# A change to a kernel

A Trainium2 kernel in raw Bass. Each change is traced through the code before it is run; then its result is given, and at the end why.

## The inputs

From the reference program:

~~~python
kernel_name = 'mk_seq_postln_d2_jaxref_r8_af72a7'
~~~

The reference program's inputs, by name, type and shape:

~~~text
L0_attn_x: float32 [2, 1024, 256]
L0_attn_Wq: float32 [256, 256]
L0_attn_bq: float32 [256]
L0_attn_Wk: float32 [256, 64]
L0_attn_bk: float32 [64]
L0_attn_Wv: float32 [256, 64]
L0_attn_bv: float32 [64]
L0_attn_Wo: float32 [256, 256]
L0_attn_bo: float32 [256]
L0_attn_alpha: float32 [16]
L0_ffn_weight: float32 [256, 256]
L0_ffn_bias: float32 [256]
L1_attn_Wq: float32 [256, 256]
L1_attn_bq: float32 [256]
L1_attn_Wk: float32 [256, 256]
L1_attn_bk: float32 [256]
L1_attn_Wv: float32 [256, 256]
L1_attn_bv: float32 [256]
L1_attn_Wo: float32 [256, 256]
L1_attn_bo: float32 [256]
L1_ffn_gate_w: float32 [8, 256]
L1_ffn_wg: float32 [8, 256, 128]
L1_ffn_wu: float32 [8, 256, 128]
L1_ffn_wd: float32 [8, 128, 256]
L1_ffn_sg: float32 [256, 256]
L1_ffn_su: float32 [256, 256]
L1_ffn_sd: float32 [256, 256]
~~~

## The kernel

This version passes the check below. Parts that the changes do not touch are left out, as marked.

~~~python
from contextlib import ExitStack
import numpy as np
import concourse.bass as bass
from concourse import mybir
F32 = mybir.dt.float32
BF16 = mybir.dt.bfloat16
I32 = mybir.dt.int32
U32 = mybir.dt.uint32
ACT = mybir.ActivationFunctionType
ALU = mybir.AluOpType
AX = mybir.AxisListType
P = 128
C = 256
T = 1024
NB = 2
TPB = T // P
CT = 4
CH = CT * P
NT = NB * TPB
NC = NT // CT
HEADS = 16
HD = 16
GH = 4
NG = HEADS // GH
NI = NB * NG
# ... lines 26 to 30 left out
PRING = 3
# ... lines 32 to 38 left out
NY = HEADS + NG
FIRST = 3
BOUND = 40.0
ONES = float(np.array([0x3F803F80], np.uint32).view(np.float32)[0])
class Count:
    def __init__(self, eng, sem, base=0):
        self.eng, self.sem, self.base, self.n = eng, sem, base, 0
# ... lines 46 to 51 left out
def build(nc, a, out):
    ctx = ExitStack()
    with ctx:
        def sb(name, shape, dt=F32):
            return ctx.enter_context(nc.sbuf_tensor(name, shape, dt))
        def sem(name):
            return ctx.enter_context(nc.semaphore(name))
        ps = ctx.enter_context(nc.psum_tensor("ps", [P, 8, 512], F32))
        ident = sb("ident", [P, P])
# ... lines 61 to 71 left out
        probs = sb("probs", [P, PRING, GH, CH])
# ... lines 73 to 83 left out
        alpha = sb("alpha", [P, NY])
# ... lines 85 to 94 left out
        norms = sb("norms", [P, NC])
        guard = sb("guard", [P, 4])
        flag = sb("flag", [P, 1], I32)
# ... lines 98 to 166 left out
        def on(engine):
            def keep(f):
                programs[engine].append(f)
                return f
            return keep
# ... lines 172 to 201 left out
        def _(sp):
            for group, copies in loads.items():
                for dst, src in copies:
                    sp.dma_start(dst, src).then_inc(s_load[group], 16)
# ... lines 206 to 213 left out
        class Norm:
# ... lines 215 to 218 left out
            def sum(self, banks, summed, c=None, w=None):
                c, w = self.c if c is None else c, self.w if w is None else w
                nc.vector.tensor_tensor(w, ps[:, banks:banks + 2, :].rearrange("p k (t n) -> p (k t) n", n=C),
                                        xres[:, bass.ds(c * CT, CT), :], ALU.add).then_inc(summed, 1)
                self.dve.wait_ge(summed, FIRST + c + 1)
# ... lines 224 to 230 left out
            def scale(self):
# ... lines 232 to 254 left out
        def mxfp4(k, x, o, rows, buffers, between=None):
# ... lines 256 to 310 left out
        class FirstChunk:
# ... lines 312 to 324 left out
            def project(self, pe, half, m=0):
                pe.wait_ge(self.s_half_y, (m + 1) * NG // 2)
                if half + m > 0:
                    pe.wait_ge(self.s_half_sum, 2 * m + half)
# ... lines 329 to 335 left out
            def sum(self, dve, m=0):
                dve.wait_ge(self.s_xb, FIRST + m + 1)
                w = (first_w, w_proj)[m]
                for half in range(2):
                    dve.wait_ge(self.s_half, 2 * m + half + 1)
                    nc.vector.tensor_tensor(w[:, 2 * half:2 * half + 2, :],
                                            ps[:, 7, :].rearrange("p (t n) -> p t n", n=C),
                                            xres[:, m * CT + 2 * half:m * CT + 2 * half + 2, :], ALU.add
                                            ).then_inc(self.s_half_sum, 1)
                dve.wait_ge(self.s_half_sum, 2 * m + 2)
                dve.sem_inc(self.s_proj, 1)
                dve.sem_inc(self.s_summed, 1)
# ... lines 348 to 360 left out
        class Gates:
# ... lines 362 to 366 left out
            def logits(self, pe, m, bank):
                for t in range(CT):
                    for kk in range(2):
                        last = nc.tensor.matmul(ps[:, bank, 8 * t:8 * t + 8], xT[:, kk, t * P:(t + 1) * P],
                                                gatew[:, kk, :], start=kk == 0, stop=kk == 1)
                last.then_inc(self.s_logit, 1)
            def exp(self, act, m):
                act.wait_ge(self.s_shift, FIRST + m + 1)
                nc.scalar.activation(small[:, 2, 0:32], small[:, 1, 0:32], ACT.Exp).then_inc(self.s_soft, 1)
            def shift(self, dve, m, bank):
# ... lines 377 to 385 left out
                lg = ps[:, bank, 0:32].rearrange("p (t e) -> p t e", t=CT)
                k.then(vec.tensor_reduce(col(0), lg, AX.X, ALU.max))
                vec.tensor_tensor(v(1), lg, wide(col(0)), ALU.subtract).then_inc(self.s_shift, 1)
            def choose(self, dve, m):
# ... lines 390 to 398 left out
                k.then(vec.tensor_reduce(col(1), v(2), AX.X, ALU.add))
                k.then(vec.reciprocal(col(1), col(1)))
                k.then(vec.tensor_tensor(v(0), v(2), wide(col(1)), ALU.mult))
# ... lines 402 to 418 left out
                vec.tensor_tensor(col(0, 1), top[:, :, 0], col(2), ALU.mult)
                vec.tensor_tensor(col(1, 1), top[:, :, 1], col(2), ALU.mult)
# ... lines 421 to 423 left out
                vec.tensor_tensor(v(0), v(0), wide(col(0, 1)), ALU.mult)
                k.then(vec.tensor_tensor(v(1), v(1), wide(col(1, 1)), ALU.mult))
# ... lines 426 to 431 left out
            def first_turn(self, pe, kk):
# ... lines 433 to 435 left out
                for t in range(CT):
                    last = nc.tensor.transpose(ps[:, 7, t * P:(t + 1) * P], xs[:, t, kk * P:(kk + 1) * P], ident[:, :])
# ... lines 438 to 451 left out
                dve.sem_inc(self.s_xT, 1)
                dve.wait_ge(self.s_unused, 1)
                self.shift(dve, 0, 7)
# ... lines 455 to 460 stand in the diff
            s_w4, s_yn = loop_sem("s_w4"), loop_sem("s_yn")
            s_w4q, s_w4t, s_w4k = sem("s_w4q"), sem("s_w4t"), sem("s_w4k")
            s_a, s_a_read, s_rot, s_kept, s_sq = sem("s_a0"), sem("s_a_read"), sem("s_rot0"), sem("s_kept"), sem("s_sq0")
# ... lines 464 to 469 left out
            A, R, S, N = 0, 2, 4, 7
            LATER = 7
            ORDER = [(m, n) for m in range(NC) for n in range(NTL + 1) if n < NTL or m < 2] + [(2, NTL), (3, NTL)]
            AT = {mn: o for o, mn in enumerate(ORDER)}
            def unit(u):
                return u // NTL, u % NTL
            def part(u, term):
                m, n = unit(u)
                t, i = (tq, n) if n < 2 else (tk0, 0)
                return t[:, term, i, m * CH:(m + 1) * CH]
            def rot(u):
                b, j = u // (NU // 2), u % (NU // 2)
                o = 2048 * b + 512 * j if j < 4 else 4096 + 2048 * b + 512 * (j - 4)
                return ops_mem[:, o:o + 512]
            @on("tensor")
            def _(pe):
                def room(m, n):
                    if AT[m, n] >= 2:
                        pe.wait_ge(s_a_read, AT[m, n] - 1)
                def projected(u):
                    m, n = unit(u)
                    room(m, n)
                    for kk in range(2):
                        last = nc.tensor.matmul(ps[:, A + AT[m, n] % 2, :], w0qkv[:, kk, n * P:(n + 1) * P],
                                                xT0[:, kk, m * CH:(m + 1) * CH], start=kk == 0, stop=kk == 1)
                    last.then_inc(s_a, 1)
                def values(m):
                    room(m, NTL)
                    for t in range(CT):
                        for kk in range(2):
                            last = nc.tensor.matmul(ps[:, A + AT[m, NTL] % 2, t * 64:(t + 1) * 64],
                                                    xT0[:, kk, m * CH + t * P:m * CH + (t + 1) * P],
                                                    w0qkv[:, kk, 3 * P:3 * P + 64], start=kk == 0, stop=kk == 1)
                    last.then_inc(s_a, 1)
                def begin(u):
                    if u >= 2:
                        pe.wait_ge(s_sq, u - 1)
                    nc.tensor.matmul(ps[:, R + u % 2, :], none[:, 0:P], none[:, :], start=True, stop=False
                                     ).then_inc(s_begun, 1)
                def rotate(u):
                    pe.wait_ge(s_a_read, AT[unit(u)] + 1)
                    nc.tensor.matmul(ps[:, R + u % 2, :], perm[:, :], u_sin[:, u % 2, :], start=False, stop=True
                                     ).then_inc(s_rot, 1)
                def lengths(u):
                    m, n = unit(u)
                    pe.wait_ge(s_sq, u + 1)
# ... lines 516 to 519 left out
                    lo, w = (8 * n, 8) if n < 2 else (HEADS, NG)
                    for t in range(CT):
                        last = nc.tensor.matmul(ps[:, N, t * NY + lo:t * NY + lo + w],
# ... lines 523 to 541 left out
                for u in range(NU + LATER + 2):
                    if u < NU:
# ... lines 544 to 547 left out
                    if 0 <= u - LATER < NU:
                        if (u - LATER) % NTL == 0:
                            factors((u - LATER) // NTL)
                        spread_factors(u - LATER)
                    if 0 <= u - 1 < NU:
# ... lines 553 to 555 left out
                    if 0 <= u - 2 < NU:
# ... lines 557 to 561 left out
                    if u == NU + 2:
# ... lines 563 to 573 left out
            @on("scalar")
            def _(act):
                def keep(u):
                    act.wait_ge(s_rot, u + 1)
                    nc.scalar.copy(rot(u), ps[:, R + u % 2, :]).then_inc(s_kept, 1)
                    if u >= 8:
                        act.wait_ge(s_n2, u - 7)
                    nc.scalar.activation(sq0[:, u % 8, :], ps[:, R + u % 2, :], ACT.Square).then_inc(s_sq, 1)
                def keep_hi(u):
                    act.wait_ge(s_qn, u + 1)
                    nc.scalar.copy(part(u, 0), ps[:, S + u % 3, :]).then_inc(s_hi, 1)
                def keep_mid(u):
                    act.wait_ge(s_rest, u + 1)
                    nc.scalar.copy(part(u, 1), rest[:, u % 2, :]).then_inc(s_mid, 1)
                for u in range(NU + LATER + 2):
                    if 0 <= u - LATER < NU and (u - LATER) % NTL == 0:
                        m = (u - LATER) // NTL
                        act.wait_ge(s_ynt, m + 1)
                        if m >= 2:
                            act.wait_ge(s_bc, NTL * (m - 1))
# ... lines 594 to 603 stand in the diff
                nc.gpsimd.memset(vstat[:, 0, :, :, HD:32], 1.0)
                nc.gpsimd.memset(vstat[:, 1, :, :, 0:HD], 1.0)
                nc.gpsimd.memset(rsum[:, :, :, :], 0.0)
                for u in range(NU):
                    pool.wait_ge(s_mid, u + 1)
                    nc.gpsimd.tensor_tensor(part(u, 2), rest[:, u % 2, :], part(u, 1), ALU.subtract).then_inc(s_lo, 1)
            @on("vector")
            def _(dve):
                vec = nc.vector
                def turned(u):
# ... lines 614 to 616 left out
                    for o, r in ((ps[:, R + u % 2, :], 0), (u_sin[:, u % 2, :], 1)):
                        last = vec.scalar_tensor_tensor(out=o, in0=ps[:, A + AT[m, n] % 2, :],
                                                        scalar=b_qk[0][:, n:n + 1],
                                                        in1=rope[:, r, m % 2 * CH:(m % 2 + 1) * CH],
                                                        op0=ALU.add, op1=ALU.mult)
                    last.then_inc(s_a_read, 1)
                def normalised(u):
                    dve.wait_ge(s_bc, u + 1)
                    dve.wait_ge(s_kept, u + 1)
                    vec.tensor_tensor(ps[:, S + u % 3, :], ps[:, S + u % 3, :], rot(u), ALU.mult).then_inc(s_qn, 1)
# ... lines 627 to 632 left out
                def values(m):
# ... lines 634 to 636 left out
                    bank = A + AT[m, NTL] % 2
                    for t in range(CT):
                        last = vec.tensor_tensor(dst[:, :, t, :],
                                                 ps[:, bank, t * 64:(t + 1) * 64].rearrange("p (g n) -> p g n", g=NG),
                                                 bias, ALU.add)
                    last.then_inc(s_a_read, 1)
                def factors(m, half):
# ... lines 644 to 646 left out
                    if half == 0:
# ... lines 648 to 656 left out
                    k.then(vec.tensor_tensor(f, f, y, ALU.mult))
                    k.then(vec.tensor_scalar(f, f, 1e-6, None, ALU.add))
                    k.then(vec.reciprocal(y, f))
                    k.then(vec.tensor_tensor(y3, y3, alpha[:, None, :].to_broadcast([P, CT, NY]), ALU.mult))
# ... lines 661 to 671 left out
                for u in range(NU + LATER + 2):
                    if u == 2:
                        loaded(dve, "w4")
                        mxfp4(Count(dve, s_w4), w4raw, w4a, 2, (quant1, quant2), lambda: turned(2)).then_inc(s_w4q, 1)
                    elif u < NU:
                        turned(u)
# ... lines 678 to 692 stand in the diff
                        factors(u // NTL - 1, 1)
                    if u == NU + 2:
                        values(2)
# ... lines 696 to 707 stand in the diff
        LAG = 2
        class Operands:
            def __init__(self, layer):
                self.layer = layer
                self.kh = KEYS_OF[layer]
                self.s_stacked = [sem(f"s_stacked{layer}_{buf}") for buf in range(2)]
                self.s_shifted = sem(f"s_shifted{layer}")
                self.s_zero, self.s_decided = sem(f"s_zero{layer}"), sem(f"s_decided{layer}")
                self.s_scores = sem(f"s_scores{layer}")
            def count(self, i):
                return 2 * NSLOT + (NSLOT if self.layer == 0 else 2 * NSLOT) + (2 if i < 2 else GH)
            def stack(self, sp, i):
                b, g, buf = i // NG, i % NG, i % 2
                toks = slice(b * T, (b + 1) * T)
# ... lines 722 to 728 stand in the diff
                                     tq[32 * g + HD * j:32 * g + HD * j + HD, Q_PARTS[n], :, toks]).then_inc(s, 16)
                    if self.layer == 0:
                        sp.dma_start(kT[n * HD:n * HD + HD, buf, 0, :],
# ... lines 732 to 736 left out
                if i < 2:
                    sp.dma_start(qT[ROWS:KDIM, buf, :, :], a["zeros"][:, 0:GH * T].rearrange("r (h n) -> r h n", h=GH)
                                 ).then_inc(s, 16)
                    sp.dma_start(kT[ROWS:KDIM, buf, :, :], a["ones"].rearrange("r (h n) -> r h n", h=GH)
                                 ).then_inc(s, 16)
                else:
                    for h in range(GH):
                        sp.dma_start(qT[ROWS:KDIM, buf, h, :], shiftT[32 * h:32 * h + 3, i, :]).then_inc(s, 16)
            def no_shift(self, sp):
                for h in range(GH):
                    sp.dma_start(shiftT[32 * h:32 * h + 3, :, :],
                                 a["zeros"].rearrange("r (i n) -> r i n", i=NI)).then_inc(self.s_zero, 16)
            def shift(self, dve, i):
                dve.wait_ge(self.s_stacked[i], 16 * self.count(i))
                for h in range(GH):
                    last = nc.vector.tensor_copy(qT[ROWS:KDIM, i, h, :], shiftT[32 * h:32 * h + 3, i, :])
                last.then_inc(self.s_shifted, 1)
# ... lines 754 to 763 stand in the diff
            s_dve = loop_sem(f"s_max_dve{layer}")
            s_pad = loop_sem(f"s_pad{layer}")
            s_padT = loop_sem(f"s_padT{layer}")
# ... lines 767 to 779 stand in the diff
                for b in range(NB):
                    for h in range(GH):
                        n = b * NSETS + h
# ... lines 783 to 785 left out
                        vec.tensor_scalar(qm, src, parity[:, h % 2:h % 2 + 1], None,
                                          ALU.mult)
                        src = tk[:, :, h // 2, b * T:(b + 1) * T] if layer else tk0[:, :, 0, b * T:(b + 1) * T]
                        vec.tensor_copy(km, src).then_inc(s_taken, 1)
                        for r in range(NR):
                            g, t = r // TPB, r % TPB
                            dve.wait_ge(s_row, FIRST + n * NR + r + 1)
                            rows = ps[:, 2 * (r % 2):2 * (r % 2) + 2, :].rearrange("p b n -> p (b n)")
                            k.then(vec.tensor_tensor(masked, rows[:, P * t:P * t + P], tri[:, :], ALU.add))
                            o = smax[:, b * NG + g, t, h:h + 1]
                            if t == 0:
                                k.then(vec.tensor_reduce(o, masked, AX.X, ALU.max))
                                dve.sem_inc(s_read, 1)
                            else:
                                vec.tensor_reduce(rowmax[:, 0:1], masked, AX.X, ALU.max)
                                k.then(vec.tensor_reduce(rowmax[:, 1:2], rows[:, 0:P * t], AX.X, ALU.max))
# ... lines 802 to 806 left out
                for i in range(NI):
# ... lines 808 to 810 left out
                    k.then(vec.tensor_scalar(pad[:, :, :, 0], m, -1.0, None, ALU.mult))
                    k.then(vec.scalar_tensor_tensor(out=padrest, in0=m, scalar=-1.0, in1=pad[:, :, :, 0],
                                                    op0=ALU.mult, op1=ALU.subtract))
# ... lines 814 to 817 left out
                dve.wait_ge(s_kept, FIRST + NI)
                for i in range(2):
                    ops.shift(dve, i)
            @on("vector")
# ... lines 822 to 851 stand in the diff
                        for h in range(GH):
                            n = b * NSETS + h
                            pe.wait_ge(s_taken, FIRST + n + 1)
                            for r in range(NR):
                                g, t = r // TPB, r % TPB
                                w = P * (t + 1)
                                rows = slice(32 * g, 32 * g + 32)
                                pe.wait_ge(s_read, FIRST + n * NR + r - 1)
                                for half in range((w + 511) // 512):
                                    for s in range(NSLOT):
                                        last = nc.tensor.matmul(
                                            ps[:, 2 * (r % 2) + half, 0:min(512, w - 512 * half)],
                                            qm[rows, Q_PARTS[s], t * P:(t + 1) * P],
                                            km[rows, K_PARTS[s], 512 * half:min(512 * half + 512, w)],
                                            start=s == 0, stop=s == NSLOT - 1)
                                last.then_inc(s_row, 1)
                    for i in range(NI):
                        pe.wait_ge(s_pad, FIRST + i + 1)
                        pe.wait_ge(s_kept, FIRST + i)
                        for t in range(TPB):
                            last = nc.tensor.transpose(ps[:, 4, :].bitcast(BF16)[:, t * P:(t + 1) * P],
                                                       pad[:, t, :, :].rearrange("p h n -> p (h n)"), identb[:, :])
                        last.then_inc(s_padT, 1)
                    pe.wait_ge(ops.s_shifted, 2)
        def attention(layer, ops, first, banks_free, buffer_free, gates=None, finish=None):
            kh = KEYS_OF[layer]
            s_vstat = sem(f"s_vstat{layer}")
            s_scores = ops.s_scores
            s_exp = sem(f"s_exp{layer}")
# ... lines 881 to 886 left out
            score_scale = 1.0 if layer == 0 else 0.25
            def av_bank(i, c):
                return 6 + c if i < NI - 2 else 6
            @on("sync")
            def _(sp):
                buffer_free(sp)
                ops.stack(sp, 0)
                sp.wait_ge(s_parts[layer], TILES[layer] * NC)
                ops.stack(sp, 1)
                ops.no_shift(sp)
                sp.wait_ge(ops.s_zero, 16 * GH)
                sp.wait_ge(ops.s_decided, 1)
                for i in range(2, NI):
                    ops.stack(sp, i)
# ... lines 901 to 908 left out
            def normalise(dve, i, c):
# ... lines 910 to 915 left out
                k.then(nc.vector.transpose(den[:, :].rearrange("p (j a r) -> p j a r", a=2, r=HD),
                                           rsum[:, buf, :, :, None].to_broadcast([P, CH // 32, 2, HD])))
                nc.vector.tensor_tensor(yT[:, i, c * CH:(c + 1) * CH], raw[:, :], den[:, :],
                                        ALU.mult).then_inc(s_y, 1)
                dve.wait_ge(s_y, 2 * i + c + 1)
            @on("vector")
            def _(dve):
                if layer == 1:
                    dve.wait_ge(s_v, 2 * NC)
                values(dve, 0)
                for i in range(NI):
                    more, last_but_one = i + 1 < NI, i == NI - 2
                    if more:
                        if last_but_one:
                            first.sum(dve)
                        take(dve, i, 0)
                        values(dve, i + 1)
                        if i == 0:
                            dve.wait_ge(ops.s_zero, 16 * GH)
# ... lines 935 to 937 left out
                    elif layer == 0:
                        def output():
                            take(dve, NI - 1, 0)
                            normalise(dve, NI - 1, 0)
                            first.sum(dve, 1)
# ... lines 943 to 952 left out
                    if last_but_one and layer == 1:
                        first.norm(dve)
            @on("tensor")
# ... lines 956 to 969 stand in the diff
                        last.then_inc(s_scores, 1)
# ... lines 971 to 977 stand in the diff
                        if i >= 1:
                            pe.wait_ge(s_taken, 2 * i + c - (1 if i < NI - 2 or (i, c) == (NI - 2, 0) else 0))
                    for h in range(GH):
                        last = nc.tensor.matmul(ps[32 * h:32 * h + 32, av_bank(i, c), lo:CH],
                                                vstat[:, i % 2, kt, h if kh == GH else 0, :],
                                                probs[:, s % PRING, h, 0:CH - lo],
                                                start=kt == 0, stop=kt == 4 * c + 3)
                    if kt == 4 * c + 3:
# ... lines 986 to 994 stand in the diff
                    pe.wait_ge(s_vstat, i + 1)
                    for s in range(LAG, NS):
                        scores(i, s)
# ... lines 998 to 1005 left out
                        if i == NI - 2 and s in FIRST_CHUNK:
# ... lines 1007 to 1011 left out
                    for s in range(LAG):
                        if more:
                            scores(i + 1, s)
                        values_product(i, NS - LAG + s)
            @on("scalar")
            def _(act):
                for i in range(NI):
                    for s, (c, kt) in enumerate(STEPS):
                        if i == 0 and s == 1 - layer:
                            act.wait_ge(s_parts[layer], TILES[layer] * NC)
                            if layer == 1:
                                act.wait_ge(s_v, 2 * NC)
                        lo = P * max(kt - 4 * c, 0)
                        back = i * NS + s - PRING
                        if back >= 0:
                            bi, bs = back // NS, back % NS
                            if bs in (3, NS - 1):
# ... lines 1029 to 1040 stand in the diff
            def _(pool):
                for i in range(NI):
                    if i == NI - 2:
                        pool.wait_ge(s_y, NI)
                        pool.wait_ge(s_vstat, NI // 2)
# ... lines 1046 to 1052 stand in the diff
                                                pattern=[[0, GH], [1, P]], channel_multiplier=-1
                                                ).then_inc(s_mask, 1)
                        if 1 <= i <= (NC if layer == 0 else 2) and d == 3:
                            if layer == 0 and i == 1:
                                loaded(pool, "x")
                                loaded(pool, "late")
                            if layer == 1 and i == 1:
                                pool.wait_ge(s_bo, 1)
# ... lines 1061 to 1067 stand in the diff
            if finish:
                def stacked(sp):
                    for buf in range(2):
                        sp.wait_ge(ops.s_stacked[buf], 16 * sum(ops.count(i) for i in range(buf, NI, 2)))
                finish(stacked)
            def bank_free(pe):
                pe.wait_ge(s_taken, 2 * NI)
            def outputs_there(pool):
                pool.wait_ge(s_y, 2 * NI)
            return bank_free, outputs_there
        def middle(first, bank_free, outputs_there):
            NTL = TILES[1]
# ... lines 1080 to 1085 left out
            s_hi, s_sq, s_rest, s_mid = sem("s_hi1"), sem("s_sq1"), sem("s_rest1"), sem("s_mid1")
            s_vps, s_nps, s_nmax = sem("s_vps"), sem("s_nps"), sem("s_nmax")
            s_bo_ps = sem("s_bo_ps")
            s_lo = s_parts[1]
            YF, A, R, B = 0, 2, 4, 6
            def part(c, n, term):
                t, i = (tq, n) if n < 2 else (tk, n - 2)
                return t[:, term, i, c * CH:(c + 1) * CH]
            @on("tensor")
            def _(pe):
                def turned_a4(c):
# ... lines 1097 to 1100 left out
                    for t in range(CT):
                        for kk in range(2):
                            last = nc.tensor.transpose(pt[:, kk * CH + t * P:kk * CH + (t + 1) * P],
                                                       a4[:, t, kk * P:(kk + 1) * P], identb[:, :])
                    last.then_inc(s_a4t, 1)
                def quantised(c):
                    pe.wait_ge(s_aT, c + 1)
                    if 0 < c < NC - 1:
                        pe.wait_ge(s_summed, FIRST + c + 2)
                    elif c == NC - 1:
# ... lines 1111 to 1121 left out
                def turned(c):
                    pe.wait_ge(s_x2, c + 1)
                    pe.wait_ge(s_aT, c + 1)
                    for t in range(CT):
                        for kk in range(2):
                            last = nc.tensor.transpose(ps[:, B + kk, t * P:(t + 1) * P],
                                                       xres[:, c * CT + t, kk * P:(kk + 1) * P], ident[:, :])
                    last.then_inc(s_xt_ps, 1)
                def values(c, half):
                    pe.wait_ge(s_xT1, c + 1)
                    if c > 0 and half == 0:
                        pe.wait_ge(s_turned, NTL * c)
                    elif c > 0:
                        pe.wait_ge(s_nmax, c)
                    for t in range(2):
                        for kk in range(2):
                            last = nc.tensor.matmul(ps[:, A + half, t * C:(t + 1) * C],
                                                    xT1[:, kk, (2 * half + t) * P:(2 * half + t + 1) * P],
                                                    w1qkv[:, kk, 512:768], start=kk == 0, stop=kk == 1)
                    last.then_inc(s_vps, 1)
                def projected(c, n):
# ... lines 1143 to 1151 left out
                    if u >= 2:
                        pe.wait_ge(s_sq, u - 1)
# ... lines 1154 to 1161 left out
                def lengths(c):
                    pe.wait_ge(s_sq, NTL * (c + 1))
# ... lines 1164 to 1191 left out
                pe.wait_ge(s_ffn_sum, FIRST + NC)
# ... lines 1193 to 1196 left out
            def _(act):
# ... lines 1198 to 1202 left out
                def norms(c):
# ... lines 1204 to 1207 left out
                def keep_hi(c, n):
                    u = NTL * c + n
                    act.wait_ge(s_rot, u + 1)
                    nc.scalar.copy(part(c, n, 0), ps[:, R + u % 2, :]).then_inc(s_hi, 1)
                    if c > 0:
                        act.wait_ge(s_nps, c)
                    nc.scalar.activation(sq1[:, n, :], ps[:, R + u % 2, :], ACT.Square).then_inc(s_sq, 1)
# ... lines 1215 to 1220 left out
                for c in range(NC):
# ... lines 1222 to 1225 left out
                    for half in range(2):
                        act.wait_ge(s_vps, 2 * c + half + 1)
                        t0 = c % 2 * CT + 2 * half
                        nc.scalar.copy(
                            vres[:, c // 2 * NG:(c // 2 + 1) * NG, t0:t0 + 2, :].rearrange("p g t n -> p t g n"),
                            ps[:, A + half, :].rearrange("p (t g n) -> p t g n", t=2, g=NG)).then_inc(s_v, 1)
                    if c + 1 < NC:
                        turned_back(c + 1)
                    keep_hi(c, 0)
                    keep_hi(c, 1)
                    keep_mid(c, 0)
                    if c + 1 < NC:
                        norms(c + 1)
                    keep_hi(c, 2)
                    keep_mid(c, 1)
                    keep_hi(c, 3)
                    keep_mid(c, 2)
                    keep_mid(c, 3)
            @on("gpsimd")
            def _(pool):
                def staged(m):
                    pool.wait_ge(s_proj, FIRST + m)
                    alone(pool)
                    nc.gpsimd.tensor_tensor(yst, y_of(m, 0), y_of(m, 1), ALU.add).then_inc(s_yst, 1)
                def with_bias(c):
                    pool.wait_ge(s_a4, FIRST + c + 1)
                    nc.gpsimd.tensor_tensor(x_of(c), x_of(c), b_ffn[:, None, :].to_broadcast([P, CT, C]),
                                            ALU.add).then_inc(s_xf, 1)
                def keep_lo(c, n):
                    u = NTL * c + n
                    pool.wait_ge(s_mid, u + 1)
                    nc.gpsimd.tensor_tensor(part(c, n, 2), rest[:, u % 2, :], part(c, n, 1), ALU.subtract
                                            ).then_inc(s_lo, 1)
                with_bias(0)
                outputs_there(pool)
                staged(2)
                for c in range(NC):
                    if c + 1 < NC:
                        with_bias(c + 1)
                    if c == 0:
                        staged(3)
                    for n in range(NTL):
                        keep_lo(c, n)
            @on("vector")
            def _(dve):
                vec = nc.vector
                def rotated(c, n):
# ... lines 1273 to 1275 left out
                    for o, r in ((ps[:, R + u % 2, :], 0), (u_sin[:, u % 2, :], 1)):
                        last = vec.scalar_tensor_tensor(out=o, in0=ps[:, A + n % 2, :], scalar=b_qk[1][:, n:n + 1],
                                                        in1=rope[:, r, c % 2 * CH:(c % 2 + 1) * CH],
                                                        op0=ALU.add, op1=ALU.mult)
                    last.then_inc(s_turned, 1)
                def less_hi(c, n):
# ... lines 1282 to 1285 left out
                    dve.wait_ge(s_sq, u + 1)
                    vec.tensor_tensor(rest[:, u % 2, :], ps[:, R + u % 2, :], part(c, n, 0), ALU.subtract
                                      ).then_inc(s_rest, 1)
                def sum_y(norm, m):
# ... lines 1290 to 1292 left out
                    norm.sum(YF, s_summed, m, w_proj)
                    norm.statistics(1, w_proj)
                def sum_ffn(norm, c):
# ... lines 1296 to 1299 left out
                    norm.sum(YF, s_ffn_sum, c)
# ... lines 1301 to 1305 left out
                for c in range(NC):
                    norm = Norm(dve, c + 2, s_dve_norm, w_ffn, 0, 2 if c + 2 < NC else 1, c=c + 1)
                    if c + 1 < NC:
                        first.quantise(dve, c + 1)
                    if c + 2 < NC:
# ... lines 1311 to 1314 left out
                    if c + 1 < NC:
                        sum_ffn(norm, c + 1)
                    rotated(c, 2)
                    less_hi(c, 1)
                    rotated(c, 3)
                    less_hi(c, 2)
# ... lines 1321 to 1331 stand in the diff
        expert_weights = {
            "first": [(wg.rearrange("p k (e n) -> p k e n", e=EXPERTS)[:, kk], a["wg"].rearrange(
                "e (k p) n -> p k e n", p=P)[:, kk]) for kk in range(2)] +
# ... lines 1335 to 1342 left out
        def load_experts(heads_split):
            @on("sync")
            def _(sp):
                heads_split(sp)
                for dst, src in expert_weights["first"]:
                    sp.dma_start(dst, src).then_inc(s_exp_w, 16)
                for dst, src in expert_weights["second"]:
                    sp.dma_start(dst, src).then_inc(s_down_w, 16)
        def tail(first, gates_of, bank_free, outputs_there, layer=1):
# ... lines 1352 to 1360 left out
            @on("sync")
            def _(sp):
                o = out.rearrange("(t p) n -> p t n", p=P)
                with sp.Fori(0, NC - 1) as c:
                    sp.wait_ge(s_o, FIRST + c + 1)
                    sp.dma_start(o[:, bass.ds(c * CT, CT), :], obuf).then_inc(s_stored, 16)
                for half in range(2):
                    sp.wait_ge(s_o, FIRST + NC + half)
                    t = NT - CT + 2 * half
                    sp.dma_start(o[:, t:t + 2, :], obuf[:, 2 * half:2 * half + 2, :]).then_inc(s_stored, 16)
                sp.wait_ge(s_stored, 16 + 16 * (NC + 1))
            @on("gpsimd")
            def _(pool):
                outputs_there(pool)
                with pool.Fori(2, NC) as m:
                    stage_y(pool, m, layer, s_proj, s_yst, s_xb)
            @on("scalar")
            def _(act):
                def stage_x(m):
                    act.wait_ge(s_norm, FIRST + m + 1)
                    act.wait_ge(s_xt_ps, FIRST + m)
                    nc.scalar.copy(xs, x_of(m)).then_inc(s_xs, 1)
                def gates(m):
                    act.wait_ge(s_xt_ps, FIRST + m + 1)
                    nc.scalar.copy(xT, ps[:, 2:4, :]).then_inc(s_xT, 1)
                    gates_of.exp(act, m)
                def body(c, before, behind):
                    for e in range(NE):
                        act.wait_ge(s_gu, FIRST + NE * c + e + 1)
                        act.wait_ge(s_mul, FIRST + NE * c + e - 1)
                        nc.scalar.activation(silu[:, e % 2, :], ps[:, 4 + 2 * (e % 2), :], ACT.Silu
                                             ).then_inc(s_silu, 1)
                        if e == (0 if before else 1):
                            act.wait_ge(s_cwt, FIRST + c + 1)
                            nc.scalar.copy(cwT, ps[0:32, 3, 0:256].bitcast(BF16)).then_inc(s_cwT, 1)
                        if behind and e == 8:
                            stage_x(c + 1)
                    if behind:
                        gates(c + 1)
                chunks(act, body)
            @on("tensor")
            def _(pe):
# ... lines 1403 to 1407 left out
                def turn_x(m):
                    pe.wait_ge(s_xs, FIRST + m + 1)
                    pe.wait_ge(s_h, FIRST + NE * m - (NE - EXPERTS))
                    for t in range(CT):
                        for kk in range(2):
                            last = nc.tensor.transpose(ps[:, 2 + kk, t * P:(t + 1) * P],
                                                       xs[:, t, kk * P:(kk + 1) * P], ident[:, :])
# ... lines 1415 to 1468 left out
            def _(dve):
                vec = nc.vector
                def expert(c, e):
# ... lines 1472 to 1478 left out
                    if e < EXPERTS:
                        dve.wait_ge(s_sel, FIRST + EXPERTS * c + e + 1)
                        vec.tensor_tensor(hT[:, e, :], hT[:, e, :], ps[:, 2 + e % 2, :], ALU.mult).then_inc(s_h, 1)
# ... lines 1482 to 1516 left out
                for half in range(2):
                    tiles = range(2 * half, 2 * half + 2)
                    dve.wait_ge(s_last, half + 1)
# ... lines 1520 to 1522 left out
                    dve.wait_ge(s_last_sum, half + 1)
                    end = Norm(dve, NC - 1 + half, s_dve_end, w_end, 1, 1, tiles)
                    end.stats()
                    dve.wait_ge(s_stored, 16 * NC)
                    end.apply(obuf).then_inc(s_o, 1)
        first = [FirstChunk(layer) for layer in range(2)]
        banks_free = head()
# ... lines 1530 to 1532 left out
        banks_free, buffer_free = middle(first[0], *last_item)
        @on("sync")
        def _(sp):
            sp.wait_ge(first[0].s_proj, FIRST + NC)
            sp.dma_start(wo[:, :, :], a["wo1"].rearrange("g p n -> p g n")).then_inc(s_wo1, 16)
# ... lines 1538 to 1636 left out
~~~

## The check

Each version is built for the chip and then run in the instruction-level simulator with its race detector on. The run must end, and the outputs must be finite and agree with the reference within bounds. A version can fail by a data race, a semaphore race, a deadlock, NaN or inf, wrong values, a read of memory that it has not written, or a refusal by the build. The simulator fills memory that was never written with NaN and refuses most reads of bytes that still belong to an earlier tile.

## Change 1, to the kernel above

~~~diff
--- before.py
+++ after.py
@@ -455,6 +455,12 @@
         s_parts = [sem(f"s_parts{layer}") for layer in range(2)]
         s_v, s_bo = sem("s_v1"), sem("s_bo")
         YN_COUNT, YN_HALF = 18, 11
+        s_longest, s_flag = ([sem(f"{name}{layer}") for layer in range(2)] for name in ("s_longest", "s_flag"))
+        def decide(dve):
+            nc.vector.tensor_reduce(guard[:, 0:1], alpha[:, 0:HEADS], AX.X, ALU.max, apply_absolute_value=True
+                                    ).then_inc(s_longest[0], 1)
+            dve.wait_ge(s_longest[0], 1)
+            nc.vector.tensor_scalar(flag[:, :], guard[:, 0:1], BOUND, None, ALU.is_gt).then_inc(s_flag[0], 1)
         def head():
             NTL = TILES[0]
             NU = NTL * NC
@@ -594,10 +600,10 @@
                         nc.scalar.copy(ynT[:, m % 2, :], ps[0:3 * NY, N, 256:512].bitcast(BF16)).then_inc(s_ynk, 1)
                     if 0 <= u - 1 < NU:
                         keep(u - 1)
+                    if 0 <= u - LATER < NU:
+                        keep_hi(u - LATER)
                     if 0 <= u - LATER - 1 < NU:
                         keep_mid(u - LATER - 1)
-                    if 0 <= u - LATER < NU:
-                        keep_hi(u - LATER)
                 loaded(act, "late")
             @on("gpsimd")
             def _(pool):
@@ -678,15 +684,16 @@
                     if u < 2 * NTL and u % NTL == NTL - 1:
                         if u < NTL:
                             loaded(dve, "head")
+                            decide(dve)
                         values(u // NTL)
                     if u == 5:
                         dve.wait_ge(s_w4t, 1)
                         vec.tensor_copy(wq4[:, :, :], ps[:, S, 0:256].bitcast(BF16).rearrange("p (k n) -> p k n", k=2)
                                         ).then_inc(s_w4k, 1)
+                    if 0 <= u - LATER < NU:
+                        normalised(u - LATER)
                     if 0 <= u - LATER - 1 < NU:
                         less_hi(u - LATER - 1)
-                    if 0 <= u - LATER < NU:
-                        normalised(u - LATER)
                     if u % NTL == 1 and 1 <= u // NTL <= NC:
                         factors(u // NTL - 1, 0)
                     if u % NTL == 2 and 1 <= u // NTL <= NC:
@@ -696,12 +703,21 @@
                         values(3)
                 loaded(dve, "late")
             def banks_free(pe):
+                pe.wait_ge(s_a_read, len(ORDER))
+                pe.wait_ge(s_sq, NU)
+                yield
                 pe.wait_ge(s_rest, NU)
-                pe.wait_ge(s_a_read, len(ORDER))
+                yield
             return banks_free
         STEPS = [(c, kt) for c in range(2) for kt in range(4 * c + 4)]
         NS = len(STEPS)
         DIAG = [n for n, (c, kt) in enumerate(STEPS) if kt >= 4 * c]
+        def width(s):
+            c, kt = STEPS[s]
+            return CH - P * max(kt - 4 * c, 0)
+        TOGETHER = [GH if 2 * width(s) <= CH else 2 for s in range(NS)]
+        EXPS = [sum(GH // n for n in TOGETHER[:s]) for s in range(NS + 1)]
+        NEXP = EXPS[NS]
         FIRST_CHUNK = (2, 4)
         FIRST_GATES = (8, 9, 11)
         SECOND_CHUNK = (5, 7)
@@ -722,7 +738,7 @@
                 s = self.s_stacked[buf]
                 sp.wait_ge(s_parts[self.layer], TILES[self.layer] * 2 * (b + 1))
                 if i >= 2:
-                    sp.wait_ge(self.s_scores, 2 * NS * (i - 1))
+                    sp.wait_ge(self.s_scores, NEXP * (i - 1))
                 for n in range(NSLOT):
                     for j in range(2):
                         sp.dma_start(qT[n * HD:n * HD + HD, buf, j::2, :],
@@ -754,10 +770,8 @@
             def there(self, pe, i):
                 pe.wait_ge(self.s_stacked[i % 2], 16 * sum(self.count(n) for n in range(i % 2, i + 1, 2)))
         def maxima(layer, ops):
-            s_longest = sem(f"s_longest{layer}")
             if layer == 1:
                 s_over, s_guard = sem("s_over"), sem("s_guard")
-            s_flag = sem(f"s_flag{layer}")
             s_row = loop_sem(f"s_row{layer}")
             s_read = loop_sem(f"s_row_read{layer}")
             s_taken = loop_sem(f"s_row_taken{layer}")
@@ -767,13 +781,6 @@
             s_kept = loop_sem(f"s_pad_kept{layer}")
             NR = NG * TPB
             NSETS = GH
-            if layer == 1:
-                @on("gpsimd")
-                def _(pool):
-                    pool.wait_ge(s_longest, 3)
-                    nc.gpsimd.partition_all_reduce(guard[:, 2:4], guard[:, 0:2], P,
-                                                   bass.bass_isa.ReduceOp.max).then_inc(s_over, 1)
-                    pool.wait_ge(s_over, 1)
             def fill(dve):
                 vec = nc.vector
                 dve.wait_ge(ops.s_zero, 16 * GH)
@@ -822,30 +829,26 @@
             def _(dve):
                 vec = nc.vector
                 if layer == 1:
-                    vec.memset(guard[:, 0:2], 0.0).then_inc(s_longest, 1)
-                    dve.wait_ge(s_longest, 1)
-                    for half in range(2):
-                        rows = slice(64 * half, 64 * half + 64)
-                        vec.tensor_reduce(guard[rows, half:half + 1], norms[rows, :], AX.X, ALU.max
-                                          ).then_inc(s_longest, 1)
                     dve.wait_ge(s_over, 1)
-                    vec.tensor_tensor(guard[:, 0:1], guard[:, 2:3], guard[:, 3:4], ALU.mult).then_inc(s_guard, 1)
+                    vec.tensor_reduce(guard[0:1, 2:4], ps[0:1, 7, 0:P].rearrange("p (h n) -> p h n", h=2), AX.X, ALU.max
+                                      ).then_inc(s_guard, 1)
                     dve.wait_ge(s_guard, 1)
-                    vec.tensor_scalar(flag[:, :], guard[:, 0:1], (4.0 * BOUND) ** 2, None,
-                                      ALU.is_gt).then_inc(s_flag, 1)
-                else:
-                    vec.tensor_reduce(guard[:, 0:1], alpha[:, 0:HEADS], AX.X, ALU.max,
-                                      apply_absolute_value=True).then_inc(s_longest, 1)
-                    dve.wait_ge(s_longest, 1)
-                    vec.tensor_scalar(flag[:, :], guard[:, 0:1], BOUND, None, ALU.is_gt).then_inc(s_flag, 1)
-                dve.wait_ge(s_flag, 1)
+                    vec.tensor_tensor(guard[0:1, 1:2], guard[0:1, 2:3], guard[0:1, 3:4], ALU.mult).then_inc(s_guard, 1)
+                    dve.wait_ge(s_guard, 2)
+                    vec.tensor_scalar(flag[0:1, :], guard[0:1, 1:2], (4.0 * BOUND) ** 2, None,
+                                      ALU.is_gt).then_inc(s_flag[1], 1)
+                dve.wait_ge(s_flag[layer], 1)
                 large = dve.value_load(flag[0:1, 0:1], min_val=0, max_val=1)
                 with dve.If(large > 0):
                     fill(dve)
                 dve.sem_inc(ops.s_decided, 1)
             @on("tensor")
             def _(pe):
-                pe.wait_ge(s_flag, 1)
+                if layer == 1:
+                    pe.wait_ge(s_longest[1], 1)
+                    nc.tensor.matmul(ps[0:1, 7, 0:P], guard[:, 0:1], ident[:, :], start=True, stop=True
+                                     ).then_inc(s_over, 1)
+                pe.wait_ge(s_flag[layer], 1)
                 large = pe.value_load(flag[0:1, 0:1], min_val=0, max_val=1)
                 with pe.If(large > 0):
                     for b in range(NB):
@@ -956,14 +959,16 @@
             def _(pe):
                 def scores(i, s):
                     c, kt = STEPS[s]
-                    lo = P * max(kt - 4 * c, 0)
+                    lo = CH - width(s)
                     buf = i % 2
-                    for pair in range(2):
-                        n = 2 * s + pair
-                        if i * 2 * NS + n >= 3:
-                            pe.wait_ge(s_exp, i * 2 * NS + n - 2)
-                        for h in (2 * pair, 2 * pair + 1):
-                            last = nc.tensor.matmul(ps[:, 2 * (n % 3) + h % 2, 0:CH - lo],
+                    for j in range(GH // TOGETHER[s]):
+                        n = i * NEXP + EXPS[s] + j
+                        if n >= 3:
+                            pe.wait_ge(s_exp, n - 2)
+                        for h in range(TOGETHER[s] * j, TOGETHER[s] * (j + 1)):
+                            o = h % 2 * (CH - lo) if TOGETHER[s] == GH else 0
+                            bank = 2 * (n % 3) + (h // 2 if TOGETHER[s] == GH else h % 2)
+                            last = nc.tensor.matmul(ps[:, bank, o:o + CH - lo],
                                                     kT[0:KDIM, buf, h if kh == GH else 0, kt * P:(kt + 1) * P],
                                                     qT[0:KDIM, buf, h, c * CH + lo:(c + 1) * CH],
                                                     start=True, stop=True)
@@ -971,7 +976,7 @@
                 def values_product(i, s):
                     c, kt = STEPS[s]
                     lo = P * max(kt - 4 * c, 0)
-                    pe.wait_ge(s_exp, i * 2 * NS + 2 * s + 2)
+                    pe.wait_ge(s_exp, i * NEXP + EXPS[s + 1])
                     if s in DIAG:
                         pe.wait_ge(s_mask, i * len(DIAG) + DIAG.index(s) + 1)
                     if kt == 0:
@@ -986,9 +991,11 @@
                         last.then_inc(s_out_ps, 1)
                     else:
                         last.then_inc(s_av, 1)
-                banks_free(pe)
+                free = banks_free(pe)
+                next(free)
                 ops.there(pe, 0)
                 scores(0, 0)
+                next(free)
                 scores(0, 1)
                 for i in range(NI):
                     more = i + 1 < NI
@@ -1029,12 +1036,17 @@
                                 act.wait_ge(s_out_ps, 2 * bi + (1 if bs == 3 else 2))
                             else:
                                 act.wait_ge(s_av, (NS - 2) * bi + bs + 1 - (1 if bs > 3 else 0))
-                        for pair in range(2):
-                            n = 2 * s + pair
-                            act.wait_ge(s_scores, 2 * NS * i + n + 1)
-                            nc.scalar.activation(probs[:, s % PRING, 2 * pair:2 * pair + 2, 0:CH - lo],
-                                                 ps[:, 2 * (n % 3):2 * (n % 3) + 2, 0:CH - lo],
-                                                 ACT.Exp, scale=score_scale).then_inc(s_exp, 1)
+                        for j in range(GH // TOGETHER[s]):
+                            n = NEXP * i + EXPS[s] + j
+                            act.wait_ge(s_scores, n + 1)
+                            o = probs[:, s % PRING, TOGETHER[s] * j:TOGETHER[s] * (j + 1), 0:CH - lo]
+                            banks = ps[:, 2 * (n % 3):2 * (n % 3) + 2, :]
+                            if TOGETHER[s] == GH:
+                                o = o.rearrange("p (b h) n -> p b h n", b=2)
+                                banks = banks[:, :, 0:2 * (CH - lo)].rearrange("p b (h n) -> p b h n", h=2)
+                            else:
+                                banks = banks[:, :, 0:CH - lo]
+                            nc.scalar.activation(o, banks, ACT.Exp, scale=score_scale).then_inc(s_exp, 1)
                 if gates:
                     gates.exp(act, 0)
             @on("gpsimd")
@@ -1046,7 +1058,7 @@
                         for g in range(NG // 2):
                             first.stage(g, 0)
                     for d, s in enumerate(DIAG):
-                        pool.wait_ge(s_exp, i * 2 * NS + 2 * s + 2)
+                        pool.wait_ge(s_exp, i * NEXP + EXPS[s + 1])
                         alone(pool)
                         block_ = probs[:, s % PRING, :, 0:P]
                         nc.gpsimd.affine_select(out=block_, in_=block_, compare_op=ALU.is_ge, fill=0.0, base=0,
@@ -1061,7 +1073,7 @@
                             add_bias(i - 1, layer, first.s_xb)
                         if i == NI - 1 and d < NG // 2:
                             if d == 0:
-                                pool.wait_ge(s_scores, 2 * NS * (NI - 1))
+                                pool.wait_ge(s_scores, NEXP * (NI - 1))
                             first.stage(d, 1)
                 pool.wait_ge(first.s_half_y, NG)
                 nc.gpsimd.sem_inc(first.s_yst, 2)
@@ -1321,11 +1333,15 @@
                     less_hi(c, 3)
                     dve.wait_ge(s_nps, c + 1)
                     vec.tensor_reduce(norms[:, c:c + 1], ps[:, A + 1, :], AX.X, ALU.max).then_inc(s_nmax, 1)
+                dve.wait_ge(s_nmax, NC)
+                vec.tensor_reduce(guard[:, 0:1], norms[:, :], AX.X, ALU.max).then_inc(s_longest[1], 1)
                 dve.wait_ge(s_bo_ps, 1)
                 vec.tensor_tensor(b_o[1][:, :], ps[:, YF, 0:C], b_o[1][:, :], ALU.add).then_inc(s_bo, 1)
             def banks_free(pe):
                 pe.wait_ge(s_nmax, NC)
                 pe.wait_ge(s_bo, 1)
+                yield
+                yield
             def buffer_free(sp):
                 sp.wait_ge(s_x2, NC)
             return banks_free, buffer_free
~~~

### Trace

1. The hunks, in order.
- New `s_longest`, `s_flag` lists and `decide(dve)`: `guard[:, 0:1]`, `flag`, reads `alpha`.
- Head ACT loop: `keep_hi` moves before `keep_mid`.
- Head DVE loop: `decide` at the "head" load; `normalised` moves before `less_hi`.
- Head `banks_free` becomes a generator: `s_a_read` and `s_sq` first, `s_rest` second.
- `width`, `TOGETHER`, `EXPS`, `NEXP` are added; `stack` waits `NEXP * (i - 1)`.
- `maxima`: the Pool all-reduce goes; layer 1 uses a matmul into bank 7, `s_over`, `s_guard`, `flag[0:1]`.
- `scores`, `values_product`, exp, the mask and the stage wait are recounted; narrow steps pack two heads into a bank.
- `middle`: a reduce of `norms` into `guard[:, 0:1]`; `banks_free` with two yields.

2. New names. The generator over two names yields two lists, so `s_longest, s_flag = (...)` unpacks. `decide` sits under `u % NTL == NTL - 1` and `u < NTL`. The printed units (`n < 2`, else `tk0`) give `NTL` = 3, so it runs once, at u=2, right after `loaded(dve, "head")`. The load table with `alpha` is left out. Inside, reduce, wait 1, compare gives the read-after-write its semaphore, and `dve.wait_ge(s_flag[0], 1)` comes before the load on DVE.

3. Does an early flag let PE overrun head's banks in layer 0? If the flag is 0, PE skips the body. If it is 1, each row set first does `pe.wait_ge(s_taken, FIRST + n + 1)`, which only DVE's `fill` raises, after DVE's whole head program. Its last `less_hi` follows the last kept copy and the last length factors, hence the last square. The body cannot start early.

4. Can the reordering lock head? At step u ACT does `keep(u-1)`, `keep_hi(u-7)`, `keep_mid(u-8)`; DVE does `turned(u)`, `normalised(u-7)`, `less_hi(u-8)`.
- u=7: `normalised(0)` needs `s_bc` 1 from PE step 7 and `s_kept` 1 from ACT step 1; `keep_hi(0)` then gets `s_qn` 1.
- u=8: `normalised(1)`, then `less_hi(0)`, whose high part ACT made at step 7. `keep_hi(1)` needs `s_qn` 2, `keep_mid(0)` needs `s_rest` 1. Neither DVE instruction needs an ACT instruction later in that step.
- Middle, u=10: `spread_factors(3)` reuses bank 4, whose earlier unit 0 was read by `less_hi(0)` at DVE step 8. `less_hi(2)` reuses `rest` slot 0; unit 0 went through `keep_mid(0)` at ACT step 8 and Pool.
- Last: u=NU+7 gives `keep_mid(NU-1)` and `less_hi(NU-1)`, within the range NU+9.
The guards at the head of `less_hi` and `spread_factors` are left out, but three S banks and two slots cover the shifted distance. No cycle appears.

5. Split `banks_free`. Banks 0,1 are A, freed by `s_a_read` at `len(ORDER)`. Banks 2,3 are R: DVE writes precede `s_a_read`, and ACT reads each with `copy` and then `Square`, incrementing `s_sq`. The Trainium skill's PSUM page calls ScalarE's queue strict FIFO, and `begin(u)` reuses an R bank on `s_sq` too. `scores(0, 0)` is n=0 in banks 0,1 and n=1 in banks 2,3. `scores(0, 1)` puts n=2 in banks 4,5, which are S, only after the second `next(free)` and its `s_rest` NU. Product bank 6 comes later still. The split matches the banks.

6. Does exp(0,0) now write `probs[:, 0]` too soon, if another buffer shares that memory? The layout lines are left out. ACT's own head loop ends with `keep_mid(NU-1)`, which does `act.wait_ge(s_rest, u + 1)` = NU. The exp lies behind that on the same queue, and the score it waits for lies behind `s_a_read`. It has the same prerequisites as before.

7. Does `scores(0,0)` wait for something behind it? `there(pe, 0)` needs `stack(sp, 0)`, which needs `s_parts` for batch 0 only; DVE, ACT and Pool supply that without further PE work. No loop.

8. Counts. NS=12; widths 512,384,256,128,512,512,512,512,512,384,256,128. `TOGETHER` = 2,2,4,4,2,2,2,2,2,2,4,4; `EXPS` = 0,2,4,5,6,8,10,12,14,16,18,19,20; NEXP=20. PE and ACT each increment once per group, so 20 per item on both sides. `stack(2)` waits 20, all of item 0. Pool's late stage waits 20·(NI−1), all earlier items.

9. Bank reuse. Group n uses pair n%3 and waits `s_exp` ≥ n−2, so exp n−3 has completed. n=3 waits 1; n=4 (s=2) waits 2; n=5 (s=3) waits 3; n=20 (next item, s=0) waits 18, which is exp 17 at s=9. All are the exact predecessor on that pair.

10. Liveness. `scores(i, s)` needs an exp of step s−2 at the latest in most places: s=4's n=7 needs n=4, at s=2. Exp of step s−2 needs the product of s−5, which PE issued earlier. At the turn, n=21 needs exp 18 (s=10), which needs product 7; n=22 needs exp 19 (s=11), needing product 8, and the loop has done up to 9. It moves.

11. Packed layout. Step 2: w=256, heads 0,1 in the pair's first bank at 0 and 256, heads 2,3 in the second. Exp reads `p b (h n)` and writes `(b h)`, so head 2b+h meets bank b, half h. At w=128 columns end at 256. Each matmul has `start=True, stop=True` with nothing accumulating, so clearing the bank's bits (the PSUM page's shared-bank warning) harms no sum. Three free dims fit the access pattern. `values_product` and the mask wait for `EXPS[s + 1]`, all heads of step s.

12. Layer 1 guard. `middle` waits `s_nmax` NC, then writes all 128 partitions of `guard[:, 0:1]` and raises `s_longest[1]`. PE waits for it; the matmul with `guard` [128,1] as stationary and fp32 `ident` [128,128] as moving gives [1,128] in bank 7. That is the column laid in a row, maximum over 64 and 64: the same halves as `rows` 0:64 and 64:128. DVE waits `s_over`, then `s_guard` 1 and 2, so each dependent read is waited for. `flag[0:1]` is all that is loaded.

13. Is anyone still on bank 7? In `middle` the printed user is `turned` (B + kk = 6, 7); its transposed copy must exist before `values` at `s_xT1`, thus before `s_nps` and the last `s_nmax`. DVE's remaining bias add is in bank 0. PE's next step waits `s_flag[1]`, after DVE's read of bank 7. DVE's reduce has one PSUM input and SBUF output on partition 0, which is legal.

14. Removed Pool block: its waits `s_longest` 3 and `s_over` went along with the producers, and `s_over` now has one increment and one waiter. Layer 1's generator puts both waits before the first yield, and exactly two `next` calls follow, so no StopIteration arises.

15. Weighing. No fault was followed to a failure. The riskiest new access is `scores(0, 0)` into banks 0–3 before `s_rest` NU, closed by `pe.wait_ge(s_a_read, len(ORDER))` and `pe.wait_ge(s_sq, NU)`. The remaining doubt lies in left-out head waits and the load group of `alpha`. The forecast is a pass.

Verdict before the run: it passes the check (chance of passing: 87 in 100).

### Result

The version passed the check.

## Why change 1 passed

A near version failed with a data race:

~~~text
RaceCondition: Single-core race (core 0)
READ(norms) without proper synchronization with prior op WRITE(norms) which is DVE instruction #481, but this READ is only synchronized with DVE instructions through #478.
Prior Instruction I-5712 : DVE TensorReduce wait:S[s_nps]>=4 out=[dt.float32@norms_set+3:[[4, 128], [1, 1]]] in=[dt.float32@ps_set+1536:[[4096, 128], [1, 512]]] op=AluOpType.max axis=AxisListType.X  update:S[s_nmax]++1
Current Instruction I-5715 : DVE TensorReduce out=[dt.float32@guard_set:[[4, 128], [1, 1]]] in=[dt.float32@norms_set:[[4, 128], [1, 4]]] op=AluOpType.max axis=AxisListType.X  update:S[s_longest1]++1
~~~

From that version to this one:

~~~diff
--- before.py
+++ after.py
@@ -830,5 +830,4 @@
                 vec = nc.vector
                 if layer == 1:
-                    vec.tensor_reduce(guard[:, 0:1], norms[:, :], AX.X, ALU.max).then_inc(s_longest[1], 1)
                     dve.wait_ge(s_over, 1)
                     vec.tensor_reduce(guard[0:1, 2:4], ps[0:1, 7, 0:P].rearrange("p (h n) -> p h n", h=2), AX.X, ALU.max
@@ -1335,4 +1334,6 @@
                     dve.wait_ge(s_nps, c + 1)
                     vec.tensor_reduce(norms[:, c:c + 1], ps[:, A + 1, :], AX.X, ALU.max).then_inc(s_nmax, 1)
+                dve.wait_ge(s_nmax, NC)
+                vec.tensor_reduce(guard[:, 0:1], norms[:, :], AX.X, ALU.max).then_inc(s_longest[1], 1)
                 dve.wait_ge(s_bo_ps, 1)
                 vec.tensor_tensor(b_o[1][:, :], ps[:, YF, 0:C], b_o[1][:, :], ALU.add).then_inc(s_bo, 1)
~~~

The place that could most easily have broken is the new layer 1 reduce of `norms` in `middle`. Each chunk's `vec.tensor_reduce(norms[:, c:c + 1], ps[:, A + 1, :], AX.X, ALU.max).then_inc(s_nmax, 1)` writes one column on DVE, and the reduce into `guard[:, 0:1]` on the same DVE reads all of them. Queue order is no fence there: the Trainium skill's VectorE page says the DRAIN does not make a same-engine read-after-write safe, and names a semaphore first among what removes the hazard.

`dve.wait_ge(s_nmax, NC)` directly before the reduce supplies it. Each chunk adds one, so NC = 4 is reached only when all four columns are written.

The near version had the same reduce at the head of layer 1's DVE program in `maxima`, without that wait. Its message names the pair: I-5712, which writes `norms_set+3` and raises `s_nmax`, and I-5715, which reads four columns and is synchronized with DVE only through #478, while the write is #481. The earlier columns are not what it reports; the last one is. The rule comes from the message and the skill page together.

The other shortened order, `scores(0, 0)` before `pe.wait_ge(s_rest, NU)`, uses banks 0 to 3, which the `s_a_read` and `s_sq` waits free.

On a chip. No chip run of this version is shown, and a pass in the simulator leaves that open.

The trace in hindsight. The forecast was right. Step 12 decided it: it has DVE wait for `s_nmax` NC before the reduce of `norms`, though it does not say that DVE's own queue order would not have sufficed, which is the point of the near failure. Step 15 ranked the early scores as the riskiest access instead; that place holds too, by step 5. One sentence of step 10 is false: `scores(i, s)` does not need an exp of step s−2 at the latest in most places. Where the step before has two groups, the second group needs the first exp of step s−1, as n=9 at s=5 needs exp 6 at s=4; that holds at s=1 and s=5 to 9, half of the steps. The conclusion stands, since the exp of step s−1 needs the product of s−4 by `PRING` = 3, which PE issues before `scores(i, s)`. Recounted: `EXPS` ends at 20, and n=20 waits for `s_exp` 18, the exp of group 17 at s=9. Step 4 rested on the left-out guards of `less_hi` and `spread_factors`, step 6 on an unprinted layout, and steps 2 and 15 on the unprinted load group of `alpha`; the result settles these for the simulator only.

To carry over. When a reduce over columns written one at a time by the same Vector engine is added or moved, check that a wait that covers the last column's write, or an explicit drain, stands before it, since queue order alone does not make the read safe.
